# Start of the projection phase: loading, normalising, transposing and copying the first chunk of tokens tile by tile, with the constant copies moved to another engine

A Trainium2 kernel in raw Bass, reviewed for correctness before it was run.

## The reference

~~~python
import numpy as np
import jax
import jax.numpy as jnp
def _softmax(x, axis=-1):
    return jax.nn.softmax(x, axis=axis)
def _gelu(x):
    return jax.nn.gelu(x, approximate=True)
def _silu(x):
    return jax.nn.silu(x)
def _sigmoid(x):
    return jax.nn.sigmoid(x)
def _layernorm(x, axis=-1, eps=1e-05):
    m = jnp.mean(x, axis=axis, keepdims=True)
    v = jnp.var(x, axis=axis, keepdims=True)
    return (x - m) / jnp.sqrt(v + eps)
def _scatter_add(tgt, idx, src, axis=0):
    return tgt.at[idx].add(src)
def _segment_sum(src, seg, n):
    return jax.ops.segment_sum(src, seg, n)
kernel_name = 'mk_prb_d1_jaxref_r4_9857e3'
def setup_inputs(seed: int=0):
    np.random.seed(seed)
    _w = jnp.asarray
    def _L0_attn_setup():
        import jax, jax.numpy as jnp
        import numpy as np
        import math
        DIM, NHEAD, WINDOW = (256, 16, 128)
        DK = DIM // NHEAD
        key = jax.random.key(seed)
        k1, k2, k3 = jax.random.split(key, 3)
        x = jax.random.normal(k1, (4, 512, DIM), dtype=jnp.float32)
        w_qkv = jax.random.normal(k2, (3 * DIM, DIM), dtype=jnp.float32) * (1.0 / math.sqrt(DIM))
        w_proj = jax.random.normal(k3, (DIM, DIM), dtype=jnp.float32) * (1.0 / math.sqrt(DIM))
        return {'x': x, 'w_qkv': w_qkv, 'w_proj': w_proj}
    _L0_attn_in = _L0_attn_setup()
    def _L0_ffn_setup():
        import jax, jax.numpy as jnp
        import numpy as np
        B, S, H, I, E, K = (2, 128, 256, 128, 64, 8)
        key = jax.random.key(seed)
        ks = jax.random.split(key, 8)
        return {'hidden_states': jax.random.normal(ks[0], (B, S, H), dtype=jnp.float32), 'router_w': jax.random.normal(ks[1], (H, E), dtype=jnp.float32) * 0.02, 'shared_gate_w': jax.random.normal(ks[2], (H, I), dtype=jnp.float32) * 0.02, 'shared_up_w': jax.random.normal(ks[3], (H, I), dtype=jnp.float32) * 0.02, 'shared_down_w': jax.random.normal(ks[4], (I, H), dtype=jnp.float32) * 0.02, 'expert_gate_k': jax.random.normal(ks[5], (E, H, I), dtype=jnp.float32) * 0.02, 'expert_up_k': jax.random.normal(ks[6], (E, H, I), dtype=jnp.float32) * 0.02, 'expert_down_k': jax.random.normal(ks[7], (E, I, H), dtype=jnp.float32) * 0.02}
    _L0_ffn_in = _L0_ffn_setup()
    _d = {'L0_attn_x': _L0_attn_in['x'], 'L0_attn_w_qkv': _L0_attn_in['w_qkv'], 'L0_attn_w_proj': _L0_attn_in['w_proj'], 'L0_ffn_router_w': _L0_ffn_in['router_w'], 'L0_ffn_shared_gate_w': _L0_ffn_in['shared_gate_w'], 'L0_ffn_shared_up_w': _L0_ffn_in['shared_up_w'], 'L0_ffn_shared_down_w': _L0_ffn_in['shared_down_w'], 'L0_ffn_expert_gate_k': _L0_ffn_in['expert_gate_k'], 'L0_ffn_expert_up_k': _L0_ffn_in['expert_up_k'], 'L0_ffn_expert_down_k': _L0_ffn_in['expert_down_k']}
    _x0 = _d['L0_attn_x']
    _d['L0_attn_x'] = jax.random.normal(jax.random.fold_in(jax.random.key(seed), 1), (4, 1024, 256), dtype=_x0.dtype)
    del _x0
    return _d
def reference(L0_attn_x, L0_attn_w_qkv, L0_attn_w_proj, L0_ffn_router_w, L0_ffn_shared_gate_w, L0_ffn_shared_up_w, L0_ffn_shared_down_w, L0_ffn_expert_gate_k, L0_ffn_expert_up_k, L0_ffn_expert_down_k):
    def _L0_attn_ref(x, w_qkv, w_proj):
        import jax, jax.numpy as jnp
        import numpy as np
        import math
        DIM, NHEAD, WINDOW = (256, 16, 128)
        DK = DIM // NHEAD
        B, T, C = x.shape
        qkv = jnp.einsum('btc,oc->bto', x, w_qkv)
        q, k, v = jnp.split(qkv, 3, axis=-1)
        def heads(t):
            return t.reshape(B, T, NHEAD, DK).transpose(0, 2, 1, 3)
        q, k, v = (heads(q), heads(k), heads(v))
        attn = jnp.einsum('bhqd,bhkd->bhqk', q, k) / math.sqrt(DK)
        idx = jnp.arange(T)
        mask = jnp.abs(idx[None, :] - idx[:, None]) > WINDOW
        attn = jnp.where(mask[None, None], -1000000000.0, attn)
        p = jax.nn.softmax(attn, axis=-1)
        out = jnp.einsum('bhqk,bhkd->bhqd', p, v)
        out = out.transpose(0, 2, 1, 3).reshape(B, T, C)
        return jnp.einsum('btc,oc->bto', out, w_proj)
    def _L0_ffn_ref(hidden_states, router_w, shared_gate_w, shared_up_w, shared_down_w, expert_gate_k, expert_up_k, expert_down_k):
        import jax, jax.numpy as jnp
        import numpy as np
        B, S, H, I, E, K = (2, 128, 256, 128, 64, 8)
        logits = jnp.einsum('bsh,he->bse', hidden_states.astype(jnp.float32), router_w)
        affinity = jax.nn.sigmoid(logits)
        top_scores, top_idx = jax.lax.top_k(affinity, K)
        top_w = top_scores / (jnp.sum(top_scores, axis=-1, keepdims=True) + 1e-09)
        one_hot = jax.nn.one_hot(top_idx, E, dtype=top_w.dtype)
        router_mask = jnp.einsum('bske,bsk->bse', one_hot, top_w).astype(hidden_states.dtype)
        shared = jnp.einsum('bsi,ih->bsh', jax.nn.silu(hidden_states @ shared_gate_w) * (hidden_states @ shared_up_w), shared_down_w)
        gate_out = jnp.einsum('bsh,ehi->bsei', hidden_states, expert_gate_k)
        up_out = jnp.einsum('bsh,ehi->bsei', hidden_states, expert_up_k)
        expert_act = jax.nn.silu(gate_out) * up_out
        routed = jnp.einsum('bsei,eih->bsh', expert_act * router_mask[..., None], expert_down_k)
        return shared + routed
    x = L0_attn_x
    xn = _layernorm(x, axis=-1)
    x = x + _L0_attn_ref(xn, L0_attn_w_qkv, L0_attn_w_proj) + _L0_ffn_ref(xn, L0_ffn_router_w, L0_ffn_shared_gate_w, L0_ffn_shared_up_w, L0_ffn_shared_down_w, L0_ffn_expert_gate_k, L0_ffn_expert_up_k, L0_ffn_expert_down_k)
    return x
_drawn_inputs = setup_inputs
def setup_inputs(seed=0):
    import zlib
    import numpy as np
    out = dict(_drawn_inputs(seed))
    spreads = {}
    factors = {'L0_ffn_router_w': 8.0,
     'L0_ffn_shared_gate_w': 4.846,
     'L0_ffn_shared_up_w': 4.784,
     'L0_ffn_shared_down_w': 4.809,
     'L0_ffn_expert_gate_k': 8.0,
     'L0_ffn_expert_up_k': 8.0,
     'L0_ffn_expert_down_k': 8.0}
    for name, (base, spread) in spreads.items():
        noise = np.random.default_rng([zlib.crc32(name.encode()), seed]).standard_normal(out[name].shape)
        drawn = base * np.exp(spread * noise) if base else spread * noise
        out[name] = jnp.asarray(drawn.astype(out[name].dtype))
    for name, factor in factors.items():
        out[name] = (out[name] * factor).astype(out[name].dtype)
    return out
~~~

## The kernel before

This version passed the check below.

Parts that the change does not touch are left out, as marked.

~~~python
from contextlib import ExitStack
from itertools import count
import numpy as np
import concourse.bass as bass
from concourse import mybir
F32 = mybir.dt.float32
BF16 = mybir.dt.bfloat16
F16 = mybir.dt.float16
I32 = mybir.dt.int32
ALU = mybir.AluOpType
ACT = mybir.ActivationFunctionType
AX = mybir.AxisListType
P = 128
B, T, D = 4, 1024, 256
NTOK = B * T
NTILE = NTOK // P
NH, DK = 16, 16
TT = T // P
NE, K, I = 64, 8, 128
EPS = 1e-5
MAGIC = float(0x5F3759DF)
NEG = -1.0e30
CH = 512
NCH = NTOK // CH
TPC = CH // P
NSPLIT = 3
NQK, NROWS = 3, 3
Q_RUNS, K_RUNS = ((0, 3, 0), (3, 2, 1), (5, 1, 2)), ((0, 3, 0), (3, 2, 0), (5, 1, 0))
KS = 6 * DK
KM = KS + 2
NU = B * NH
HG = 4
NG = NU // HG
NQ = 2
GPB = NG // B
NB_ROUTED = (NTOK * K) // P + NE
W_COL = D
ROW = D + NE
WCOLS = 2 * 2 * I + D
XR = 16
WR = 16
WARM = 8
YR = 4
MB = 3
HIGH = NTOK // 2 - 1
MINE = float(1 << 20)
IOTA = 6 * P + 2 * MB
VALUE = IOTA + NB_ROUTED
NCONST = VALUE + NTILE
LAG = 2
CUT = TT // 2 + 1
PARTS = (0, CUT), (CUT, TT)
PACK, PACK_BITS = 4, 6
WORD = (1 << (PACK * PACK_BITS)) - 1
NUMBER = count()
class Chain:
    def __init__(self, engine, semaphore, base=0):
        self.engine, self.semaphore, self.base, self.n = engine, semaphore, base, 0
    def done(self, instruction):
        instruction.then_inc(self.semaphore, 1)
        self.n += 1
    def wait(self):
        self.engine.wait_ge(self.semaphore, self.base + self.n)
def project(nc, ctx, x, w_qk, w_vr, w_exp, c_f32, keep):
    q_d, k_d, rows_d = keep["q_d"], keep["k_d"], keep["rows_d"]
    ident, cb, v_sb, banks, res = keep["ident"], keep["cb"], keep["v_sb"], keep["banks"], keep["res"]
    consts, chosen, base, slot, iota, xT_all = keep["routing"]
    before, ones_b = cb[:, P:2 * P], cb[:, 2 * P:3 * P]
    def sb(name, shape, dt=F32):
        return ctx.enter_context(nc.sbuf_tensor(name, shape, dt))
    def sem(name):
        return ctx.enter_context(nc.semaphore(name))
    parts = keep["wb"][:, 0:WARM * WCOLS].bitcast(BF16).rearrange("p (j o n t) -> p j o n t", j=2, o=4, n=NSPLIT)
    rows = sb("rows", [P, NROWS, TPC, ROW])
    wqk = sb("wqk", [P, 2, 2 * D])
    wvr = sb("wvr", [P, 2, D + NE])
    stats = sb("stats", [P, 2 * TPC, 6])
    small = sb("small", [P, 10, 2 * TPC])
    rest = sb("rest", [P, NQK, CH])
    both = sb("ex_and_affinities", [P, 2, 2, TPC, NE])
    ex, aff = both[:, 0, :, :, :], both[:, 1, :, :, :]
    two = sb("marked_and_weights", [P, 2, TPC, NE])
    marked, weights = two[:, 0, :, :], two[:, 1, :, :]
    best = sb("best", [P, TPC, K])
    rsum = sb("rsum", [P, 2, 2, TPC])
    XT, QK, VR, CNT = 0, 2, 5, 7
    totals = banks[CNT][:, TPC * NE:(TPC + 1) * NE]
    consts_in, weights_in = sem("consts_in"), sem("weights_in")
    x_in = [sem(f"x_in{c}") for c in range(NCH)]
    consts_ready = sem("consts_ready")
    dve_a, dve_b, dve_c = sem("dve_a"), sem("dve_b"), sem("dve_c")
    xn_ready, turned, xT_ready = sem("xn_ready"), sem("turned"), sem("xT_ready")
    qk_ready, hi_ready, rest_ready, mid_ready, lo_ready = (
        sem("qk_ready"), sem("hi_ready"), sem("rest_ready"), sem("mid_ready"), sem("lo_ready"))
    parts_out, rows_out, w_sh, shared_in = keep["parts_out"], keep["rows_out"], keep["w_sh"], keep["shared_in"]
    vr_ready, vr_free, ex_ready, aff_ready = sem("vr_ready"), sem("vr_free"), sem("ex_ready"), sem("aff_ready")
    chosen_ready, share_ready, count_ready, count_read = (
        sem("chosen_ready"), sem("share_ready"), sem("count_ready"), sem("count_read"))
    weights_ready, rows_ready = sem("weights_ready"), sem("rows_ready")
    def reach(engine, semaphore, value):
        if value > 0:
            engine.wait_ge(semaphore, value)
    def store_part(queue, c, o):
        for k in range(2):
            at = c // 2 * (D // (HG * DK)) + (o % 2) * 2 + k
            mine = parts[k * HG * DK:(k + 1) * HG * DK, c % 2, o, :, :]
            for first, n, part in Q_RUNS if o < 2 else ((0, NSPLIT, 0),):
                src = mine[:, part:part + 1, :].to_broadcast([HG * DK, n, CH]) if o < 2 else mine
                queue.dma_start((q_d, k_d)[o // 2][at, c % 2, first:first + n, :, :, :]
                                .rearrange("n d h t -> (d h) n t"), src).then_inc(parts_out[c % 2], 16)
    def sync(sp):
        def load(c):
            sp.dma_start(res[:, c * TPC:(c + 1) * TPC, :], x[c * TPC:(c + 1) * TPC, :, :]
                         .rearrange("n p c -> p n c")).then_inc(x_in[c], 16)
        load(0)
        sp.dma_start(consts[:, :], c_f32).then_inc(consts_in, 16)
        sp.dma_start(wvr[:, :, :], w_vr).then_inc(weights_in, 16)
        sp.dma_start(wqk[:, :, :], w_qk).then_inc(weights_in, 16)
        for c in range(1, NCH):
            load(c)
        sp.dma_start(w_sh[:, :], w_exp[NE, :, :]).then_inc(shared_in, 16)
        for c in range(NCH):
            for o in range(2 if c == NCH - 1 else 4):
                sp.wait_ge(lo_ready, c * 4 + o + 1)
                store_part(sp, c, o)
            sp.wait_ge(rows_ready, c + 1)
            sp.dma_start(rows_d[c * CH:(c + 1) * CH, :].rearrange("(n p) c -> p n c", p=P),
                         rows[:, c % NROWS, :, :]).then_inc(rows_out[c % NROWS], 16)
    def scalar(act):
        def copy_xT(c):
            act.wait_ge(turned, c + 1)
            nc.scalar.copy(xT_all[:, :, c * CH:(c + 1) * CH], keep["psum"][:, XT:XT + 2, :]).then_inc(xT_ready, 1)
        def take_vr(c, t):
            act.wait_ge(vr_ready, c * TPC + t + 1)
            nc.scalar.copy(v_sb[:, c // 2 * NH:(c // 2 + 1) * NH, c % 2 * TPC + t, :],
                           banks[VR + t % 2][:, 0:D].rearrange("p (h d) -> p h d", h=NH))
            if t == 0:
                reach(act, aff_ready, c - 1)
            nc.scalar.activation(ex[:, c % 2, t, :], banks[VR + t % 2][:, D:D + NE], ACT.Exp, scale=-1.0
                                 ).then_inc(vr_free, 1)
        def add_one(c):
            act.wait_ge(vr_free, (c + 1) * TPC)
            nc.scalar.activation(ex[:, c % 2, :, :], ex[:, c % 2, :, :], ACT.Copy, bias=1.0).then_inc(ex_ready, 1)
        def take_hi(c, o):
            if o == 0:
                reach(act, parts_out[c % 2], c // 2 * (16 * 16))
            act.wait_ge(qk_ready, c * 4 + o + 1)
            nc.scalar.activation(parts[:, c % 2, o, 0, :], banks[QK + (c * 4 + o) % NQK][:, :], ACT.Copy,
                                 scale=0.25 if o < 2 else 1.0).then_inc(hi_ready, 1)
        def take_mid(c, o):
            act.wait_ge(rest_ready, c * 4 + o + 1)
            nc.scalar.copy(parts[:, c % 2, o, 1, :], rest[:, (c * 4 + o) % NQK, :]).then_inc(mid_ready, 1)
        copy_xT(0)
        for c in range(NCH):
            take_vr(c, 0)
            if c > 0:
                take_mid(c - 1, 3)
            for t in range(1, TPC):
                take_vr(c, t)
            add_one(c)
            take_hi(c, 0)
            take_mid(c, 0)
            take_hi(c, 1)
            if c + 1 < NCH:
                copy_xT(c + 1)
            take_mid(c, 1)
            take_hi(c, 2)
            take_mid(c, 2)
# ... lines 169 to 173 left out
    def gpsimd(pool):
        for c in range(NCH):
# ... lines 176 to 180 left out
            nc.gpsimd.tensor_tensor(weights[:, :, :], aff[:, c % 2, :, :],
                                    chosen[:, (c + 1) * TPC:(c + 2) * TPC, :], ALU.mult
                                    ).then_inc(weights_ready, 1)
            pool.wait_ge(weights_ready, c + 1)
            nc.gpsimd.tensor_tensor(rows[:, c % NROWS, :, W_COL:W_COL + NE], weights[:, :, :],
                                    rsum[:, c % 2, 1, :].unsqueeze(2).to_broadcast([P, TPC, NE]),
                                    ALU.mult).then_inc(rows_ready, 1)
    def vector(dve):
        var, cho = Chain(dve, dve_a), Chain(dve, dve_b)
        def columns(c):
            first = 0 if c == 0 else (c - 1) % 2 * TPC
            return first, slice(0, TPC if c in (0, NCH - 1) else 2 * TPC)
        def moments(c):
            dve.wait_ge(x_in[c], 16)
            for t in range(TPC):
                var.done(nc.vector.bn_stats(stats[:, columns(c)[0] + t, :], res[:, c * TPC + t, :]))
        def sums(c):
            _, w = columns(c)
            var.wait()
            var.done(nc.vector.tensor_tensor(small[:, 0, w], stats[:, w, 1], stats[:, w, 4], ALU.add))
            var.done(nc.vector.tensor_tensor(small[:, 1, w], stats[:, w, 1], stats[:, w, 4], ALU.subtract))
            var.done(nc.vector.tensor_tensor(small[:, 2, w], stats[:, w, 2], stats[:, w, 5], ALU.add))
        def means(c):
            _, w = columns(c)
            var.wait()
            var.done(nc.vector.tensor_scalar(small[:, 5, w], small[:, 0, w], 0.5, None, ALU.mult))
            var.done(nc.vector.tensor_tensor(small[:, 1, w], small[:, 1, w], small[:, 1, w], ALU.mult))
            var.done(nc.vector.tensor_scalar(small[:, 2, w], small[:, 2, w], 1.0 / D, EPS, ALU.mult, ALU.add))
        def variance(c):
            _, w = columns(c)
            var.wait()
# ... lines 212 to 223 left out
        ROOT = 6, 4, 6, 9
# ... lines 225 to 236 left out
            var.done(nc.vector.scalar_tensor_tensor(small[:, ROOT[n + 1], w], small[:, 8, w], 1.5,
                                                    small[:, ROOT[n], w], ALU.add, ALU.mult))
        def roots(c):
            sums(c)
            means(c)
            variance(c)
            halve(c)
            guess(c)
            for n in range(3):
                square(c, n)
                error(c)
                better(c, n)
        def normalise(c):
            var.wait()
            reach(dve, rows_out[c % NROWS], c // NROWS * 16)
            reach(dve, turned, c - NROWS + 1)
            for t in range(TPC):
                at = columns(c)[0] + t
                done = nc.vector.tensor_scalar(rows[:, c % NROWS, t, 0:D], res[:, c * TPC + t, :],
                                               small[:, 5, at:at + 1], small[:, 9, at:at + 1],
                                               ALU.subtract, ALU.mult)
            done.then_inc(xn_ready, 1)
        def leave(c, o):
            n = c * 4 + o
            dve.wait_ge(hi_ready, n + 1)
            reach(dve, lo_ready, n - NQK + 1)
            nc.vector.scalar_tensor_tensor(rest[:, n % NQK, :], banks[QK + n % NQK][:, :], 0.25 if o < 2 else 1.0,
                                           parts[:, c % 2, o, 0, :], ALU.mult, ALU.subtract
                                           ).then_inc(rest_ready, 1)
        def affinities(c):
            dve.wait_ge(ex_ready, c + 1)
            reach(dve, rows_ready, c - 1)
            nc.vector.reciprocal(aff[:, c % 2, :, :], ex[:, c % 2, :, :]).then_inc(aff_ready, 1)
        def maxima(c):
            dve.wait_ge(aff_ready, c + 1)
            for t in range(TPC):
                cho.done(nc.vector.max(best[:, t, :], aff[:, c % 2, t, :]))
# ... lines 274 to 285 left out
            cho.wait()
            dve.wait_ge(chosen_ready, c + 1)
            nc.vector.reciprocal(rsum[:, c % 2, 1, :], rsum[:, c % 2, 0, :]).then_inc(share_ready, 1)
        def count(c):
            dve.wait_ge(count_ready, c + 1)
            dve.wait_ge(dve_c, c + 1)
            nc.vector.tensor_tensor(slot[:, (c + 1) * TPC:(c + 2) * TPC, :],
                                    banks[CNT][:, 0:TPC * NE].rearrange("p (t e) -> p t e", t=TPC),
                                    base[:, c + 1:c + 2, :].to_broadcast([P, TPC, NE]), ALU.add)
            nc.vector.tensor_tensor(base[:, c + 2, :], base[:, c + 1, :], totals, ALU.add).then_inc(dve_c, 1)
            dve.sem_inc(count_read, 1)
        moments(0)
        roots(0)
        normalise(0)
        dve.wait_ge(consts_in, 16)
        nc.vector.tensor_copy(ident[:, :], consts[:, 0:P]).then_inc(consts_ready, 1)
        nc.vector.tensor_copy(cb[:, :], consts[:, P:6 * P]).then_inc(consts_ready, 1)
        nc.vector.tensor_copy(iota[:, :], consts[:, IOTA:IOTA + NB_ROUTED])
        nc.vector.memset(base[:, 1, :], 0.0).then_inc(dve_c, 1)
        moments(1)
        moments(2)
        roots(1)
        for c in range(NCH):
            if c > 0:
                leave(c - 1, 3)
            if c + 1 < NCH:
                normalise(c + 1)
            if c + 3 < NCH:
                moments(c + 3)
            n = c + 2
            if n % 2 and n < NCH:
                sums(n)
# ... lines 318 to 343 left out
                better(n, 2)
            else:
                leave(c, 0)
                affinities(c)
                if c > 0:
                    count(c - 1)
                maxima(c)
                leave(c, 1)
                for t in range(TPC):
                    mark(c, t)
                add_best(c)
                choose(c)
                leave(c, 2)
                share(c)
        leave(NCH - 1, 3)
        count(NCH - 1)
    def tensor(pe, ahead):
        def transposes(c):
            pe.wait_ge(xn_ready, c + 1)
            reach(pe, xT_ready, c)
            for t in range(TPC):
                for h in range(2):
                    done = nc.tensor.transpose(banks[XT + h][:, t * P:(t + 1) * P],
                                               rows[:, c % NROWS, t, h * P:(h + 1) * P], ident[:, :])
            done.then_inc(turned, 1)
        def count(c):
            def tiles(first, n):
                at = (c + 1) * TPC + first
                return chosen[:, at:at + n, :].rearrange("p n e -> p (n e)")
            pe.wait_ge(chosen_ready, c + 1)
            reach(pe, count_read, c)
            nc.tensor.matmul(banks[CNT][:, 0:TPC * NE], before, tiles(0, TPC), start=True, stop=False,
                             skip_group_check=True)
            for t in range(1, TPC):
                nc.tensor.matmul(banks[CNT][:, t * NE:TPC * NE], ones_b, tiles(0, TPC - t), start=False,
                                 stop=(t == TPC - 1), skip_group_check=True)
            for t in range(TPC):
                done = nc.tensor.matmul(totals, ones_b, tiles(t, 1), start=(t == 0), stop=(t == TPC - 1),
                                        skip_group_check=True)
            done.then_inc(count_ready, 1)
        def values_affinities(c, t):
            reach(pe, vr_free, c * TPC + t - 1)
            for h in range(2):
                done = nc.tensor.matmul(banks[VR + t % 2][:, 0:D + NE],
                                        xT_all[:, h, c * CH + t * P:c * CH + (t + 1) * P], wvr[:, h, :],
                                        start=(h == 0), stop=(h == 1))
            done.then_inc(vr_ready, 1)
        def query_key(c, o):
            n = c * 4 + o
            reach(pe, rest_ready, n - NQK + 1)
            for h in range(2):
                done = nc.tensor.matmul(banks[QK + n % NQK][:, :], wqk[:, h, o * P:(o + 1) * P],
                                        xT_all[:, h, c * CH:(c + 1) * CH], start=(h == 0), stop=(h == 1))
            done.then_inc(qk_ready, 1)
        pe.wait_ge(consts_ready, 1)
        transposes(0)
        pe.wait_ge(consts_ready, 2)
        pe.wait_ge(weights_in, 32)
        for c in range(NCH):
            pe.wait_ge(xT_ready, c + 1)
            for t in range(TPC):
                values_affinities(c, t)
            if c > 0:
                count(c - 1)
            query_key(c, 0)
            query_key(c, 1)
            if c + 1 < NCH:
                transposes(c + 1)
            query_key(c, 2)
            query_key(c, 3)
        ahead(pe)
        count(NCH - 1)
    left = {"rows": rows, "rest": rest, "wqk": wqk, "wvr": wvr, "both": both, "two": two, "rest_ready": rest_ready,
            "vr_free": vr_free, "count_read": count_read, "lo_ready": lo_ready, "rows_ready": rows_ready,
            "counted": dve_c}
    return (sync, scalar, gpsimd, vector, tensor), left
def load_weights(sp, keep, w_exp, e):
    place = e % WR
    sp.dma_start(keep["wb"][:, place * WCOLS:(place + 1) * WCOLS], w_exp[e, :, :]).then_inc(keep["w_in"][place], 16)
def fields(engine, table, n, at, most):
    regs = [engine.alloc_register(f"entry_{next(NUMBER)}") for k in range(n)]
    engine.load(regs, table[0:1, bass.ds(at, n)])
    return [bass.RuntimeValue.of_register_unchecked(reg, min_val=0, max_val=most) for reg in regs]
def unpack(words, k, most):
# ... lines 428 to 434 left out
def route(nc, ctx, keep, w_exp, left):
    meta_d = keep["meta_d"]
    consts, chosen, base, slot, iota, xT_all = keep["routing"]
    meta, packed, idx8, slot_ids, banks = (keep[name] for name in ("meta", "packed", "idx8", "slot_ids", "banks"))
    ident, res, w_sh, ends_row = keep["ident"], keep["res"], keep["w_sh"], keep["ends_row"]
    def sb(name, shape, dt=F32):
        return ctx.enter_context(nc.sbuf_tensor(name, shape, dt))
    def sem(name):
        return ctx.enter_context(nc.semaphore(name))
    HB = 3
    hot_b = left["rows"].rearrange("p n t c -> p (n t c)").bitcast(F16).rearrange("p (n k b) -> p n k b", n=HB, k=K)
    hot_l = left["rest"].rearrange("p n t -> p (n t)").bitcast(F16).rearrange("p (n k l) -> p n k l", n=HB, k=K)
    hot_v = [tile.bitcast(F16).rearrange("p (k l) -> p k l", k=K) for tile in
             (consts[:, 0:K * P // 2], *(chosen.rearrange("p n e -> p (n e)")[:, h * K * P:(h + 1) * K * P]
                                         for h in range(2)))]
    gate = left["wqk"]
# ... lines 451 to 461 left out
    unused = sb("unused", [P, NB_ROUTED], F16)
    value = consts[:, VALUE:VALUE + NTILE]
    IDLE = NTOK // 2 // P
    dve_r, meta_ready, meta_out, meta_in = sem("dve_r"), sem("meta_ready"), sem("meta_out"), sem("meta_in")
# ... lines 466 to 475 left out
    G, NUMS, U, Y = 0, 2, 4, 6
    def sync(sp):
        for j in range(2):
            sp.wait_ge(parts_out[j], 16 * 16 * (NCH // 2))
        for j in range(NROWS):
            sp.wait_ge(rows_out[j], 16 * len(range(j, NCH, NROWS)))
        sp.sem_inc(rows_stored, 1)
        for e in range(WARM):
# ... lines 484 to 492 left out
    def vector(dve):
# ... lines 494 to 541 left out
        def table():
            for c in range(MB):
                chain.done(nc.vector.scalar_tensor_tensor(
                    junk[:, :], ends, consts[:, 6 * P + c:6 * P + c + 1], one, ALU.is_le, ALU.mult,
                    accum_out=cols[:, c:c + 1]))
                chain.wait()
# ... lines 548 to 551 left out
        for n in range(NTILE):
            c, t = divmod(n, TPC)
            if n >= HB:
                dve.wait_ge(lanes_scaled, n - HB + 1)
            elif n == 0:
                dve.wait_ge(lo_ready, NCH * 4)
            one_hot(hot_l[:, n % HB, :, :], 0, n, P).then_inc(lanes_ready, 1)
            if n >= HB:
                dve.wait_ge(hot_used, n - HB + 1)
            else:
                dve.wait_ge(rows_stored, 1)
            one_hot(hot_b[:, n % HB, :, :], 1, n, NB_ROUTED).then_inc(blocks_ready, 1)
# ... lines 564 to 592 left out
    def scalar(act):
# ... lines 594 to 598 left out
        def put(c, h):
            n = c * TPC + 2 * h
            act.wait_ge(y_taken, (c - 1) * 2 + h + 1)
            nc.scalar.copy(banks[Y + h], res[:, n:n + 2, :].rearrange("p n c -> p (n c)")).then_inc(x_put, 1)
        def take(c):
            for h in range(2):
                n = c * TPC + 2 * h
                act.wait_ge(y_ready, c * 2 + h + 1)
                nc.scalar.copy(res[:, n:n + 2, :].rearrange("p n c -> p (n c)"), banks[Y + h]
                               ).then_inc(y_taken, 1)
            if c + 1 < NCH:
# ... lines 610 to 631 left out
    def gate_up(pe, c, part):
        if c > 1 and part == 0:
            pe.wait_ge(act_ready, c - 1)
        for h in range(2):
            w = h * 2 * I + part * I
            last = nc.tensor.matmul(banks[(G, U)[part] + c % 2], w_sh[:, w:w + I],
                                    xT_all[:, h, c * CH:(c + 1) * CH], start=(h == 0), stop=(h == 1))
        if part == 1:
            last.then_inc(gu_ready, 1)
# ... lines 641 to 643 left out
    def tensor(pe):
        def down(c, h):
# ... lines 646 to 648 left out
            for t in (2 * h, 2 * h + 1):
# ... lines 650 to 652 left out
                if c == 0:
                    last = nc.tensor.matmul(out, ident[:, :], res[:, t, :], start=False, stop=True,
                                            skip_group_check=True)
            last.then_inc(y_ready, 1)
# ... lines 657 to 692 left out
LOADS = 1 + len(K_RUNS)
def load_stack(sp, keep, g, q, half, k):
    first, n, part = (0, KS // DK, 0) if k == 0 else K_RUNS[k - 1]
    which = min(k, 1)
    sp.dma_start(keep["qk"][first * DK:(first + n) * DK, q, which, :, half * CH:(half + 1) * CH],
                 keep[("q_d", "k_d")[which]][bass.ds(g, 1), half, part:part + n, :, :, :]
                 .rearrange("g n d h t -> (g n d) h t")).then_inc(keep["qk_in"][q][half], 16)
def load_stacks(sp, keep, g, q, half):
    for k in range(LOADS):
        load_stack(sp, keep, g, q, half, k)
def window(i):
    return max(i - 1, 0), min(i + 2, TT)
def opening_tiles(nc, ctx):
    def sb(name, shape, dt=F32):
        return ctx.enter_context(nc.sbuf_tensor(name, shape, dt))
    def sem(name):
        return ctx.enter_context(nc.semaphore(name))
# ... lines 710 to 718 left out
def experts(nc, ctx, keep, w_exp):
    rows_d, y_d = keep["rows_d"], keep["y_d"]
    ident, ends_row, packed, slot_ids, banks, wb = (
        keep[name] for name in ("ident", "ends_row", "packed", "slot_ids", "banks", "wb"))
    def sb(name, shape, dt=F32):
        return ctx.enter_context(nc.sbuf_tensor(name, shape, dt))
    def sem(name):
        return ctx.enter_context(nc.semaphore(name))
    def sems(name, n):
        return [sem(f"{name}{i}") for i in range(n)]
    NW, NX, NB, LEAD, XLEAD = 4, 4, 4, 4, 6
# ... lines 730 to 735 left out
    wgu = keep["spare"].rearrange("p (n h c) -> p n h c", n=NW, h=2)
    x_in, w_in, y_out = sems("xb_in", XR), keep["w_in"], keep["y_out"]
    idx_ready = sem("idx_ready_x")
    px_ready, xT_ready, wgu_ready, gu_ready, gate_ready, act_ready = (
        sem("px_ready"), sem("xTe_ready"), sem("wgu_ready"), sem("gu_ready"), sem("gate_ready"), sem("act_ready"))
    y_ready, ys_ready, landed = sem("y_ready"), sem("ys_ready"), sem("landed")
    tick = sem("tick")
    PX, GU, Y = 0, 2, 6
    LAST = NB_ROUTED // XR - 1
    OPEN = NB_ROUTED - HG * TT
    ALONE = OPEN + XLEAD
    TURN = HG * (CUT + 1)
    qk, qk_in, o = keep["qk"], keep["qk_in"], keep["opening"]
    nmax, nmax_b, nmaxT, s1_ready, s1_free = (o[name] for name in ("nmax", "nmax_b", "nmaxT", "s1_ready", "s1_free"))
    ident_b, mask_prev, mask_next = (keep["cb"][:, k * P:(k + 1) * P] for k in (0, 3, 4))
    score_bank = banks[PX + 1]
    def unit(slot):
        return divmod(slot - (slot > TURN), HG)
    def row_bank(i, r):
        return banks[PX + (0 if isinstance(i, int) and i * XR + r > ALONE else r % 2)]
    assert NB_ROUTED % XR == 0 and LAST > 1 and LAST % 2 == 1 and MB * P >= NB_ROUTED + WR
    def first(i):
        return isinstance(i, int) and i == 0
    def exists(i, r):
        return not isinstance(i, int) or i * XR + r < NB_ROUTED
    def reach(engine, semaphore, i, n):
        if not first(i) or n > 0:
            engine.wait_ge(semaphore, i * XR + n)
    def every(engine, step):
        step(0)
# ... lines 766 to 769 left out
    with nc.Block() as block:
        @block.sync
        def _(sp):
            def relay(e):
                sp.wait_ge(w_in[e % WR], 16 * (e // WR + 1))
                sp.sem_inc(landed, 1)
            def load(e):
                end = sp.value_load(ends_row[0:1, e - WR:e - WR + 1], min_val=0, max_val=NB_ROUTED)
                sp.wait_ge(y_ready, end + 1)
# ... lines 779 to 781 left out
            for e in range(WR, NE):
                load(e)
                relay(e - LAG)
            for e in range(NE - LAG, NE):
                relay(e)
            for k in range(4 * LOADS):
                q, half, part = k // (2 * LOADS), k // LOADS % 2, k % LOADS
                sp.wait_ge(y_ready, NB_ROUTED - 8 * (4 * LOADS - k) + 1)
                load_stack(sp, keep, q, q, half, part)
            sp.wait_ge(s1_free, TURN + 1)
            for hh in range(HG):
# ... lines 793 to 795 left out
        def _(pool):
            def step(i, q):
# ... lines 798 to 803 left out
                for r in range(XR):
# ... lines 805 to 807 left out
                    nc.gpsimd.indirect_dma_start(
                        out=xb[:, r, :], out_offset=None, in_=rows_d,
                        in_offset=bass.IndirectOffsetOnAxis(ap=idx_ring[:, q, r:r + 1], axis=0)
                    ).then_inc(x_in[r], 16)
            for q in range(2):
                step(0, q)
# ... lines 814 to 818 left out
        def _(pe):
            def turn_x(i, r):
                pe.wait_ge(x_in[r % XR], i * 16 + 16 * (r // XR + 1))
                reach(pe, xT_ready, i, r if isinstance(i, int) and i * XR + r > ALONE else r - 1)
                for h in range(2):
                    last = nc.tensor.transpose(row_bank(i, r)[:, h * P:(h + 1) * P],
                                               xb[:, r % XR, h * P:(h + 1) * P], ident[:, :])
                last.then_inc(px_ready, 1)
            def gate_up(i, r):
                pe.wait_ge(wgu_ready, i * XR + r + 1)
                pe.wait_ge(xT_ready, i * XR + r + 1)
                reach(pe, act_ready, i, r - NB + 1)
                for part in range(2):
                    for h in range(2):
# ... lines 833 to 836 left out
            def down(i, r, at):
                reach(pe, ys_ready, i, r - 1)
                pe.wait_ge(act_ready, i * XR + r + 1)
                nc.tensor.matmul(banks[Y + r % 2][:, 0:D], aT[:, r % NB, :], wb[:, bass.ds(at + 4 * I, D)],
# ... lines 841 to 852 left out
            def score(slot):
                if slot == 0:
                    pe.wait_ge(xT_ready, ALONE)
                if slot > 0:
                    pe.wait_ge(s1_free, slot)
# ... lines 858 to 878 left out
        def _(act):
            def copy_x(i, r):
                reach(act, gu_ready, i, r - NX + 1)
                act.wait_ge(px_ready, i * XR + r + 1)
                nc.scalar.copy(xT[:, r % NX, :, :].rearrange("p h q -> p (h q)"), row_bank(i, r)[:, 0:D]
                               ).then_inc(xT_ready, 1)
            def silu(i, r):
                reach(act, act_ready, i, r - NB + 1)
# ... lines 887 to 976 left out
def attend(nc, ctx, keep, onorm, sums, w_proj):
# ... lines 978 to 981 left out
    def sb(name, shape, dt=F32):
        return ctx.enter_context(nc.sbuf_tensor(name, shape, dt))
    def sem(name):
        return ctx.enter_context(nc.semaphore(name))
    def sems(name, n):
        return [sem(f"{name}{i}") for i in range(n)]
    LA = TT
    HT = TT // 2
    HTOK = HT * P
# ... lines 991 to 996 left out
    LUMP = 2
    NP = 2 * LUMP
# ... lines 999 to 1004 left out
    RING = 3
# ... lines 1006 to 1010 left out
    def is_first(g):
        return isinstance(g, int) and g == 0
    def reach(engine, semaphore, value):
        if not isinstance(value, int) or value > 0:
            engine.wait_ge(semaphore, value)
    def q_ahead(g, j):
        ahead, i = divmod(j + LA, TT)
        return None if isinstance(g, int) and g + ahead >= NG else (ahead, i)
    NAHEAD = HG * TT
    LATE_AT, EARLY_AT = 0, 5
    ENTRY = {}
# ... lines 1022 to 1041 left out
    SUMS = {(1, 0): (0, 0), (1, 2): (0, 1), (2, 0): (0, 2), (2, 1): (0, 3), (2, 3): (0, 4),
            (5, 0): (1, 0), (5, 2): (1, 1), (6, 0): (1, 2), (6, 1): (1, 3), (6, 3): (1, 4)}
    with nc.Block() as block:
# ... lines 1045 to 1067 left out
        def _(pe):
# ... lines 1069 to 1109 left out
            def tile_of(t):
                return slice(t * P, (t + 1) * P)
            def turn_outputs(g, half):
                pe.wait_ge(o_read, g * 2 + half + 1)
                for t in range(HT):
                    last = nc.tensor.transpose(banks[OB + half][:, tile_of(t)], oT[:, tile_of(HT * half + t)],
# ... lines 1116 to 1166 left out
        def _(act):
# ... lines 1168 to 1174 left out
            def copy_slots(i, h):
                reach(act, y_in[h], i * (16 * K))
                nc.scalar.copy(idx_ring[:, h, :].unsqueeze(1), idx8[:, bass.ds(i * 2 + h, 1), :]).then_inc(idx_ready, 1)
            def copy_values(g, half):
                for hh in range(HG):
                    last = nc.scalar.copy(va[:, hh, half * HT:(half + 1) * HT, 0:DK],
                                          v_sb[:, bass.ds(g * HG + hh, 1), half * HT:(half + 1) * HT, :]
                                          .rearrange("p o t d -> p (o t) d"))
                last.then_inc(va_ready, 1)
            def copy_outputs(g, half):
                act.wait_ge(pv_done, g * TT + (HT + 1, TT)[half])
                if not is_first(g):
                    act.wait_ge(outs_turned, g * 2 - 1 + half)
                nc.scalar.copy(oT[:, half * HTOK:(half + 1) * HTOK], banks[OB + half]).then_inc(o_read, 1)
            def take_outputs(g, half):
                act.wait_ge(outs_turned, g * 2 + half + 1)
                o = banks[OB + half].rearrange("p (t h c) -> p t h c", t=HT, h=HG)
                tiles = slice(half * HT, (half + 1) * HT)
                nc.scalar.copy(onorm[:, tiles, g, :].rearrange("p t (h d) -> p t h d", h=HG), o[:, :, :, 0:DK])
                nc.scalar.copy(sums[:, tiles, g, :], o[:, :, :, DK]).then_inc(o_taken, 1)
            def group(g):
                for j in range(TT):
# ... lines 1197 to 1221 left out
        def _(dve):
# ... lines 1223 to 1246 left out
            DIVIDE_AT = 0, 2, 4
# ... lines 1248 to 1297 left out
        def _(pool):
            PACE, EARLY = HG * TT // (2 * K), 2
# ... lines 1300 to 1321 left out
def merge(nc, ctx, keep, onorm, sums, out):
    ident, banks, res = (keep[name] for name in ("ident", "banks", "res"))
    def sb(name, shape, dt=F32):
        return ctx.enter_context(nc.sbuf_tensor(name, shape, dt))
    def sem(name):
        return ctx.enter_context(nc.semaphore(name))
# ... lines 1328 to 1330 left out
    AHEAD = 4
# ... lines 1332 to 1335 left out
    with nc.Block() as block:
        @block.sync
        def _(sp):
            for n in range(NTILE):
                sp.wait_ge(proj_read, n + 1)
                sp.dma_start(out[n, :, :], res[:, n, :]).then_inc(stored, 16)
            sp.wait_ge(stored, 16 * NTILE)
        @block.tensor
        def _(pe):
            def turn(n):
# ... lines 1346 to 1349 left out
                for h in range(2):
                    last = nc.tensor.transpose(banks[n % 2][:, h * P:(h + 1) * P],
                                               heads[:, n % TT, n // TT, h * P:(h + 1) * P], ident[:, :])
                last.then_inc(turned, 1)
            turn(0)
            turn(1)
# ... lines 1356 to 1367 left out
        def _(act):
            for n in range(NTILE):
                if n > 1:
                    act.wait_ge(proj_ready, n - 1)
                act.wait_ge(turned, n + 1)
                nc.scalar.copy(oT2[:, n % 2, :, :].rearrange("p h q -> p (h q)"), banks[n % 2][:, 0:D]
                               ).then_inc(turned_read, 1)
# ... lines 1375 to 1391 left out
def build(nc, x, w_qk, w_vr, w_proj, w_exp, c_f32, out):
    with ExitStack() as ctx:
        def sb(name, shape, dt=F32):
            return ctx.enter_context(nc.sbuf_tensor(name, shape, dt))
        def dram(name, shape, dt=F32):
            return nc.dram_tensor(name, shape, dt, kind="Internal").ap()
        psum = ctx.enter_context(nc.psum_tensor("psum", [P, 8, 512], F32))
        keep = {
# ... lines 1400 to 1414 left out
            "qk_in": [[ctx.enter_context(nc.semaphore(f"qk_in{q}{half}")) for half in range(2)] for q in range(NQ)],
            "y_out": [ctx.enter_context(nc.semaphore(f"y_out{r}")) for r in range(YR)],
            "parts_out": [ctx.enter_context(nc.semaphore(f"parts_out{j}")) for j in range(2)],
            "rows_out": [ctx.enter_context(nc.semaphore(f"rows_out{j}")) for j in range(NROWS)],
            "wp_in": ctx.enter_context(nc.semaphore("wp_in")),
            "shared_in": ctx.enter_context(nc.semaphore("shared_in")),
            "w_in": [ctx.enter_context(nc.semaphore(f"wb_in{i}")) for i in range(WR)],
# ... lines 1422 to 1426 left out
        with ExitStack() as routing:
            def rt(name, shape, dt=F32):
                return routing.enter_context(nc.sbuf_tensor(name, shape, dt))
# ... lines 1430 to 1481 left out
def kernel(L0_attn_x, L0_attn_w_qkv, L0_attn_w_proj, L0_ffn_router_w, L0_ffn_shared_gate_w,
# ... lines 1483 to 1503 left out
    ins = [nc.dram_tensor("in_" + k, a.shape, mybir.dt.from_np(a.dtype), kind="ExternalInput").ap()
           for k, a in arrays.items()]
    out = nc.dram_tensor("out", (NTILE, P, D), F32, kind="ExternalOutput").ap()
# ... lines 1507 to 1510 left out
~~~

## The change

The change shortens the fill of the projection pipeline. Chunk 0 is loaded as two halves from the SP and ACT queues, and ScalarE instead of VectorE copies the identity and the bf16 constants. The first chunk then moves through normalise, transpose, copy and value projection one 128-token tile at a time, using `tile_normal`, `tile_turned` and `tile_copied`. Later chunks keep the chunk-wide handshake, with `xn_ready` and `turned` now counting from chunk 1.

~~~diff
--- before.py
+++ after.py
@@ -86,8 +86,9 @@
     XT, QK, VR, CNT = 0, 2, 5, 7
     totals = banks[CNT][:, TPC * NE:(TPC + 1) * NE]
     consts_in, weights_in = sem("consts_in"), sem("weights_in")
     x_in = [sem(f"x_in{c}") for c in range(NCH)]
+    x_late, tile_normal, tile_turned, tile_copied = sem("x_late"), sem("tile_normal"), sem("tile_turned"), sem("tile_copied")
     consts_ready = sem("consts_ready")
     dve_a, dve_b, dve_c = sem("dve_a"), sem("dve_b"), sem("dve_c")
     xn_ready, turned, xT_ready = sem("xn_ready"), sem("turned"), sem("xT_ready")
     qk_ready, hi_ready, rest_ready, mid_ready, lo_ready = (
@@ -99,8 +100,12 @@
     weights_ready, rows_ready = sem("weights_ready"), sem("rows_ready")
     def reach(engine, semaphore, value):
         if value > 0:
             engine.wait_ge(semaphore, value)
+    HALF = TPC // 2
+    def load_half(queue, half, semaphore):
+        queue.dma_start(res[:, half * HALF:(half + 1) * HALF, :], x[half * HALF:(half + 1) * HALF, :, :]
+                        .rearrange("n p c -> p n c")).then_inc(semaphore, 16)
     def store_part(queue, c, o):
         for k in range(2):
             at = c // 2 * (D // (HG * DK)) + (o % 2) * 2 + k
             mine = parts[k * HG * DK:(k + 1) * HG * DK, c % 2, o, :, :]
@@ -111,9 +116,9 @@
     def sync(sp):
         def load(c):
             sp.dma_start(res[:, c * TPC:(c + 1) * TPC, :], x[c * TPC:(c + 1) * TPC, :, :]
                          .rearrange("n p c -> p n c")).then_inc(x_in[c], 16)
-        load(0)
+        load_half(sp, 0, x_in[0])
         sp.dma_start(consts[:, :], c_f32).then_inc(consts_in, 16)
         sp.dma_start(wvr[:, :, :], w_vr).then_inc(weights_in, 16)
         sp.dma_start(wqk[:, :, :], w_qk).then_inc(weights_in, 16)
         for c in range(1, NCH):
@@ -127,9 +132,9 @@
             sp.dma_start(rows_d[c * CH:(c + 1) * CH, :].rearrange("(n p) c -> p n c", p=P),
                          rows[:, c % NROWS, :, :]).then_inc(rows_out[c % NROWS], 16)
     def scalar(act):
         def copy_xT(c):
-            act.wait_ge(turned, c + 1)
+            act.wait_ge(turned, c)
             nc.scalar.copy(xT_all[:, :, c * CH:(c + 1) * CH], keep["psum"][:, XT:XT + 2, :]).then_inc(xT_ready, 1)
         def take_vr(c, t):
             act.wait_ge(vr_ready, c * TPC + t + 1)
             nc.scalar.copy(v_sb[:, c // 2 * NH:(c // 2 + 1) * NH, c % 2 * TPC + t, :],
@@ -149,9 +154,20 @@
                                  scale=0.25 if o < 2 else 1.0).then_inc(hi_ready, 1)
         def take_mid(c, o):
             act.wait_ge(rest_ready, c * 4 + o + 1)
             nc.scalar.copy(parts[:, c % 2, o, 1, :], rest[:, (c * 4 + o) % NQK, :]).then_inc(mid_ready, 1)
-        copy_xT(0)
+        def copy_consts():
+            act.wait_ge(consts_in, 16)
+            nc.scalar.copy(ident[:, :], consts[:, 0:P]).then_inc(consts_ready, 1)
+            nc.scalar.copy(cb[:, :], consts[:, P:6 * P]).then_inc(consts_ready, 1)
+        def copy_tile(t):
+            act.wait_ge(tile_turned, t + 1)
+            nc.scalar.copy(xT_all[:, :, t * P:(t + 1) * P], keep["psum"][:, XT:XT + 2, t * P:(t + 1) * P]
+                           ).then_inc(tile_copied if t < TPC - 1 else xT_ready, 1)
+        load_half(act, 1, x_late)
+        copy_consts()
+        for t in range(TPC):
+            copy_tile(t)
         for c in range(NCH):
             take_vr(c, 0)
             if c > 0:
                 take_mid(c - 1, 3)
@@ -192,8 +208,10 @@
             return first, slice(0, TPC if c in (0, NCH - 1) else 2 * TPC)
         def moments(c):
             dve.wait_ge(x_in[c], 16)
             for t in range(TPC):
+                if c == 0 and t == HALF:
+                    dve.wait_ge(x_late, 16)
                 var.done(nc.vector.bn_stats(stats[:, columns(c)[0] + t, :], res[:, c * TPC + t, :]))
         def sums(c):
             _, w = columns(c)
             var.wait()
@@ -248,15 +266,20 @@
                 better(c, n)
         def normalise(c):
             var.wait()
             reach(dve, rows_out[c % NROWS], c // NROWS * 16)
-            reach(dve, turned, c - NROWS + 1)
+            if c >= NROWS:
+                dve.wait_ge(tile_turned, TPC)
+            reach(dve, turned, c - NROWS)
             for t in range(TPC):
                 at = columns(c)[0] + t
                 done = nc.vector.tensor_scalar(rows[:, c % NROWS, t, 0:D], res[:, c * TPC + t, :],
                                                small[:, 5, at:at + 1], small[:, 9, at:at + 1],
                                                ALU.subtract, ALU.mult)
-            done.then_inc(xn_ready, 1)
+                if c == 0:
+                    done.then_inc(tile_normal, 1)
+            if c > 0:
+                done.then_inc(xn_ready, 1)
         def leave(c, o):
             n = c * 4 + o
             dve.wait_ge(hi_ready, n + 1)
             reach(dve, lo_ready, n - NQK + 1)
@@ -297,10 +320,8 @@
         moments(0)
         roots(0)
         normalise(0)
         dve.wait_ge(consts_in, 16)
-        nc.vector.tensor_copy(ident[:, :], consts[:, 0:P]).then_inc(consts_ready, 1)
-        nc.vector.tensor_copy(cb[:, :], consts[:, P:6 * P]).then_inc(consts_ready, 1)
         nc.vector.tensor_copy(iota[:, :], consts[:, IOTA:IOTA + NB_ROUTED])
         nc.vector.memset(base[:, 1, :], 0.0).then_inc(dve_c, 1)
         moments(1)
         moments(2)
@@ -358,15 +379,21 @@
         leave(NCH - 1, 3)
         count(NCH - 1)
     def tensor(pe, ahead):
         def transposes(c):
-            pe.wait_ge(xn_ready, c + 1)
-            reach(pe, xT_ready, c)
+            if c > 0:
+                pe.wait_ge(xn_ready, c)
+                pe.wait_ge(xT_ready, c)
             for t in range(TPC):
+                if c == 0:
+                    pe.wait_ge(tile_normal, t + 1)
                 for h in range(2):
                     done = nc.tensor.transpose(banks[XT + h][:, t * P:(t + 1) * P],
                                                rows[:, c % NROWS, t, h * P:(h + 1) * P], ident[:, :])
-            done.then_inc(turned, 1)
+                if c == 0:
+                    done.then_inc(tile_turned, 1)
+            if c > 0:
+                done.then_inc(turned, 1)
         def count(c):
             def tiles(first, n):
                 at = (c + 1) * TPC + first
                 return chosen[:, at:at + n, :].rearrange("p n e -> p (n e)")
@@ -399,10 +426,15 @@
         transposes(0)
         pe.wait_ge(consts_ready, 2)
         pe.wait_ge(weights_in, 32)
         for c in range(NCH):
-            pe.wait_ge(xT_ready, c + 1)
+            if c > 0:
+                pe.wait_ge(xT_ready, c + 1)
             for t in range(TPC):
+                if c == 0 and t < TPC - 1:
+                    pe.wait_ge(tile_copied, t + 1)
+                elif c == 0:
+                    pe.wait_ge(xT_ready, 1)
                 values_affinities(c, t)
             if c > 0:
                 count(c - 1)
             query_key(c, 0)
~~~

## The check

The check is the build for the chip, then a run in the instruction-level simulator with its race detector on. The run must end, and the outputs must be finite and agree with the reference within bounds. The ways it can end:

A. it passes
B. a data race: two accesses to the same memory (SBUF, PSUM or DRAM) that nothing orders, a PSUM bank conflict among them
C. a semaphore race: a wait that different increments can meet, or an increment or clear that is not ordered with a wait and can change what the wait sees
D. deadlock or hang: instructions wait on each other for ever, whether the build finds the cycle, the simulator stops, or the run times out
E. NaN or inf turns up in an output or on the way
F. wrong values: finite, but they differ from the reference by more than the check allows
G. a read of memory that was never written or still holds another tile's data, or an access out of bounds
H. the build refuses the kernel: no space, an operand or instruction that the hardware rules do not allow, or a check of the builder such as low-precision accumulation
I. the chip stops the program with an error

## The review, before the run

**PSUM banks XT and XT+1 during chunk 0 (least trusted).** Previously PE wrote all four tiles of both banks and incremented `turned` once. ACT then read both banks whole, and PE returned only after `reach(pe, xT_ready, c)`. Writer and reader never shared a bank in time.

Now PE runs, for each t, `pe.wait_ge(tile_normal, t + 1)`, two transposes into `banks[XT + h][:, t * P:(t + 1) * P]`, and an increment of `tile_turned`. ACT runs `act.wait_ge(tile_turned, t + 1)` and reads `keep["psum"][:, XT:XT + 2, t * P:(t + 1) * P]`.

After tile 0, `tile_turned` is 1 and ACT may read columns 0:128 of banks 0 and 1. PE waits only for `tile_normal >= 2`, which comes from DVE, and then writes columns 128:256 of the same banks. No PE wait on `tile_copied` lies between those transposes; its first one is in the later loop, before `values_affinities`. So copies 0, 1 and 2 are each unordered with the transposes of later tiles.

The bytes are disjoint, but both banks and all four quadrants are shared. The Trainium skill's PSUM page says TensorE writing while ScalarE reads one bank and quadrant is a collision even at disjoint columns.

The overlap is also likely in time. By the skill's cycle table the ACT copy of 256 elements takes about (172+256)/1.2 ≈ 357 ns. The DVE normalise of one tile takes about (58+128)/0.96 ≈ 194 ns if it reaches its two-element mode, so tile 1 is ready about when tile 0 has been turned.

The surrounding code avoids this pattern. VR alternates two banks, and each use takes 320 columns. `row_bank` falls back to one bank with a stricter `xT_ready` wait, instead of splitting 512 columns in two.

**`xT_ready`, `tile_copied`.** `copy_tile` gives `tile_copied` 1, 2, 3 and then `xT_ready` 1. `values_affinities(0, t)` waits for t+1 on `tile_copied`, and for `xT_ready >= 1` at t = 3. `query_key(0, *)` follows that wait. `copy_xT(c)` takes `xT_ready` to c+1, as before. Safe.

**`xn_ready`, `turned`.** `normalise(c)` for c ≥ 1 brings `xn_ready` to c, and `transposes(c)` waits for c. `turned` becomes c, and `copy_xT` waits for c. Safe.

**`rows` reuse.** At c = 3, `dve.wait_ge(tile_turned, TPC)` covers chunk 0. At c = 4, `reach(dve, turned, c - NROWS)` waits for 1, which is chunk 1. The `rows_out` wait is unchanged. Safe.

**Halved load.** `x_in[0]` receives one increment of 16 for tiles 0 and 1, and `x_late` one of 16 for tiles 2 and 3. `moments(0)` waits for `x_late` at t = 2. Later readers of `res` are behind DVE through `tile_normal`. Safe.

**Constants.** ACT waits for `consts_in`, then writes `ident` and `cb`, raising `consts_ready` to 1 and 2 in order. PE waits for 1 before the transposes and 2 before the bf16 matmuls. DVE keeps its own `consts_in` wait for `iota`. ACT later overwrites `consts[:, 0:512]` as `hot_v`, which is ordered behind its own read: it waits for `lanes_ready` from DVE, which has passed the many `hi_ready` waits in `leave`. Safe.

**`xT_all`.** ACT writes tile t+1 while PE reads tile t, with disjoint columns in SBUF. The earlier version already overlapped `copy_xT(c + 1)` with `query_key(c, 2)` in this way. Safe.

**Deadlock.** ACT issues its DMA and copies the constants before waiting on PE. PE waits on ACT's constants and DVE's tiles. DVE waits only on DMAs at that point. There is no cycle.

**Numerics and build.** The arithmetic is the same. An ACT copy of the identity and masks should round to bf16 as before. No new SBUF is taken, and four more semaphores are unlikely to be too many.

The remaining doubt is whether the detector judges PSUM by bank or by byte. By byte, nothing found here fails.

A 0.23, B 0.68, C 0.03, D 0.02, E 0.005, F 0.01, G 0.01, H 0.01, I 0.005
Forecast: B.

## The result

The version failed with a data race.

~~~text
PsumBankConflict: PSUM bank conflict (core 0): Activation READ(psum) and the earlier PE WRITE(psum) both use PSUM bank 0, partitions 0-31, and nothing orders them: the earlier instruction is PE instruction #5 and engine Activation is only synchronized with PE instructions through #2. Two engines may not access one 2048-byte PSUM bank within the same 32-partition quadrant at the same time, reads included and whether or not their bytes overlap (here partitions 0-127 on PE and 0-127 on Activation): the bank is one single-ported RAM per partition and the hardware does not arbitrate. On trn2 the NEFF runs to completion and NRT reports TRAINIUM_NC_ERROR_TYPE_PSUM_COLLISION (NRT_EXEC_COMPLETED_WITH_ERR, code 1004), a colliding read can return corrupted data and a colliding Activation or DVE write is mostly dropped; measured for every pairing of a PE write, an Activation read or write and a DVE read or write in one block, clean across quadrants and across banks. Order the two with a semaphore wait, or put them on different banks. (neuron-cc's scheduler fences such pairs, in a pass concourse does not run; Tile serializes the accesses to each PSUM bank.)
Prior Instruction I-1626 :  PE Matmult wait:S[tile_normal]>=3 out=[dt.float32@psum_set+256:[[4096, 128], [1, 128]]] in=[dt.float32@ident_set:[[128, 128], [1, 128]], dt.float32@rows_set+640:[[3840, 128], [1, 128]]] start_tensor_calc=True stop_tensor_calc=True is_transpose=True tile_size=(128, 128) tile_position=(0, 0) 
Current Instruction I-268 : ACT TensorCopy wait:S[tile_turned]>=1 out=[dt.float32@wb_and_xT_all_or_onorm_set+6144:[[14336, 128], [4096, 2], [1, 128]]] in=[dt.float32@psum_set:[[4096, 128], [512, 2], [1, 128]]]  update:S[tile_copied]++1
~~~

## The repair

A later version passed the same check. Against the failing version:

~~~diff
--- before.py
+++ after.py
@@ -155,19 +155,19 @@
         def take_mid(c, o):
             act.wait_ge(rest_ready, c * 4 + o + 1)
             nc.scalar.copy(parts[:, c % 2, o, 1, :], rest[:, (c * 4 + o) % NQK, :]).then_inc(mid_ready, 1)
         def copy_consts():
             act.wait_ge(consts_in, 16)
             nc.scalar.copy(ident[:, :], consts[:, 0:P]).then_inc(consts_ready, 1)
             nc.scalar.copy(cb[:, :], consts[:, P:6 * P]).then_inc(consts_ready, 1)
         def copy_tile(t):
             act.wait_ge(tile_turned, t + 1)
-            nc.scalar.copy(xT_all[:, :, t * P:(t + 1) * P], keep["psum"][:, XT:XT + 2, t * P:(t + 1) * P]
+            nc.scalar.copy(xT_all[:, :, t * P:(t + 1) * P], banks[XT + t][:, 0:D].rearrange("p (h q) -> p h q", h=2)
                            ).then_inc(tile_copied if t < TPC - 1 else xT_ready, 1)
         load_half(act, 1, x_late)
         copy_consts()
         for t in range(TPC):
             copy_tile(t)
         for c in range(NCH):
             take_vr(c, 0)
             if c > 0:
                 take_mid(c - 1, 3)
@@ -381,19 +381,20 @@
     def tensor(pe, ahead):
         def transposes(c):
             if c > 0:
                 pe.wait_ge(xn_ready, c)
                 pe.wait_ge(xT_ready, c)
             for t in range(TPC):
                 if c == 0:
                     pe.wait_ge(tile_normal, t + 1)
                 for h in range(2):
-                    done = nc.tensor.transpose(banks[XT + h][:, t * P:(t + 1) * P],
+                    out = banks[XT + t][:, h * P:(h + 1) * P] if c == 0 else banks[XT + h][:, t * P:(t + 1) * P]
+                    done = nc.tensor.transpose(out,
                                                rows[:, c % NROWS, t, h * P:(h + 1) * P], ident[:, :])
                 if c == 0:
                     done.then_inc(tile_turned, 1)
             if c > 0:
                 done.then_inc(turned, 1)
         def count(c):
             def tiles(first, n):
                 at = (c + 1) * TPC + first
                 return chosen[:, at:at + n, :].rearrange("p n e -> p (n e)")
~~~

## Which parts matter

Each of these was run through the same check:

- only the part of the repair at lines 164 to 164 (from `nc.scalar.copy(xT_all[:, :, t * P:(t + 1) * P], keep["psum"][:, XT:XT `) of the failing version: failed with a data race, as before
- only the part of the repair at lines 390 to 390 (from `done = nc.tensor.transpose(banks[XT + h][:, t * P:(t + 1) * P],`) of the failing version: failed with a data race, as before

## Why

**The fault.** In the failing version chunk 0 is handed over tile by tile, but all four tiles share PSUM banks 0 and 1 (`XT, QK, VR, CNT = 0, 2, 5, 7`). PE writes `banks[XT + h][:, t * P:(t + 1) * P]` and increments `tile_turned`. ACT waits with `act.wait_ge(tile_turned, t + 1)` and reads `keep["psum"][:, XT:XT + 2, t * P:(t + 1) * P]`.

That wait orders a tile's own transposes before its copy. Nothing orders the copy before the next tile's transposes. In the loop PE waits only for `pe.wait_ge(tile_normal, t + 1)`, which DVE raises. Its first wait on `tile_copied` comes after `transposes(0)`.

**The message, counted.** Each tile takes two transposes, so tile 0 is PE instructions #1 and #2, tile 1 is #3 and #4, and #5 is tile 2 with h = 0. The printed operands agree:
- `wait:S[tile_normal]>=3` is t = 2.
- `psum_set+256` is column 2 * 128 of bank 0.
- `rows_set+640` is 2 * ROW, with ROW = 320.

The reader carries `wait:S[tile_turned]>=1`, so it is `copy_tile(0)`. The increment to 1 sits on #2, hence "only synchronized with PE instructions through #2". The bytes are disjoint (columns 0:128 against 256:384), but bank and quadrants are the same.

The same argument leaves #3 and #4 unordered with this copy, and copies 1 and 2 unordered with the tiles after them. The message names only one pair.

The version before was ordered both ways: one `turned` increment followed all eight transposes, and `reach(pe, xT_ready, c)` held PE back until ACT had read both banks.

**The repair.** Chunk 0 now gives each tile its own bank, with both halves h side by side. PE writes `banks[XT + t][:, h * P:(h + 1) * P]`, and ACT reads `banks[XT + t][:, 0:D]`. Four tiles use banks 0 to 3 once each, so the existing `tile_turned` wait is enough, and PE may run ahead. This cures the fault rather than silencing the check: no bank is written while ACT may be reading it.

Banks 2 and 3 belong to `QK`, but `query_key(0, 0)` comes after `pe.wait_ge(xT_ready, 1)` at t = 3. ACT raises that on its copy of tile 3, after copies 0 to 2 in its own order. `transposes(1)` also waits for `xT_ready`. Later chunks keep the old layout and the chunk-wide handshake.

**Both parts are needed, as the partial runs show.**
- With the ACT line alone, PE still writes tiles 1 to 3 into banks 0 and 1 while `copy_tile(0)` reads bank 0. It now reads columns 0:256, which include tile 1's own bytes.
- With the PE line alone, `copy_tile(0)` still reads both banks 0 and 1 while PE writes tile 1 into bank 1.

Each failed with a data race. Their messages are not printed, so the exact pair in each is inferred. The repair has no unrelated lines. The halved load, the constants on ACT and the shifted counts all stay in the passing version.

A wait on `tile_copied` before each later tile's transposes should also order the banks, at the cost of the overlap (not run).

## On a chip

Yes, if the accesses overlap in time: the Trainium skill's PSUM page measured a TensorE write against a ScalarE read in one bank and quadrant as a `PSUM_COLLISION` with status 1004, disjoint columns included, and a colliding read mostly returns wrong data. Here that read fills chunk 0 of `xT_all`, from which queries, keys, values and router affinities are computed. This kernel was not run on a chip, so how often the overlap occurs is not shown.

## The review in hindsight

The review forecast B and named the right banks, engines and missing order. The deciding step was to ask what holds PE back after tile 0: "No PE wait on `tile_copied` lies between those transposes". With that it set the disjoint columns aside and judged by bank and quadrant, which is how the tool's message puts it.

Its one stated doubt, whether the detector works by bank or by byte, is settled by the message: "whether or not their bytes overlap".

The timing estimate was a simple one. It compared one copy with one normalise and looked to tile 1 as the likely collision. `copy_consts` releases PE after the `ident` copy, and ACT then still copies 640 columns into `cb` before `copy_tile(0)`. By the cycle table that review used, this is about (224+640)/1.2 = 720 ns in which PE can run ahead, if DVE has normalised tiles by then; if the constants arrive well before the first normalised tile, that copy is already over. Either way no timing is shown, so why the named write is tile 2's stays open. The verdict did not depend on it, because the order was missing at any speed.

The lines it called safe stayed in the version that passed.

## What to carry to other kernels

When a chunk-wide handshake is split into per-tile handshakes, list the PSUM banks each side touches per tile, not the columns. If the producer's next tile falls in a bank and quadrant the consumer may still be reading, the forward semaphore is not enough: give each tile its own bank or add a wait back. Change the write and the read layout together, since either half alone still raced here. When banks are borrowed from another stage, find the wait that holds that stage until the last read.
